# A change to a kernel

A Trainium2 kernel in raw Bass. Each change is traced through the code before it is run; then its result is given, and at the end why.

## The inputs

From the reference program:

~~~python
kernel_name = 'mk_seq_preln_d2_jaxref_r8_0b3ecd'
~~~

The reference program's inputs, by name, type and shape:

~~~text
L0_attn_inputs_q: float32 [1, 1024, 256]
L0_attn_wq: float32 [256, 2048]
L0_attn_bq: float32 [2048]
L0_attn_wk: float32 [256, 512]
L0_attn_bk: float32 [512]
L0_attn_wv: float32 [256, 512]
L0_attn_bv: float32 [512]
L0_attn_wo: float32 [2048, 256]
L0_attn_bo: float32 [256]
L0_ffn_gate_w: float32 [32, 256]
L0_ffn_gate_bias: float32 [32]
L0_ffn_fc1_w: float32 [128, 256]
L0_ffn_fc2_w: float32 [256, 128]
L0_ffn_w1: float32 [32, 128, 128]
L0_ffn_w2: float32 [32, 128, 128]
L0_ffn_shared_up_w: float32 [512, 256]
L0_ffn_shared_down_w: float32 [256, 512]
L1_attn_Wq: float32 [256, 256]
L1_attn_Wk: float32 [256, 256]
L1_attn_Wv: float32 [256, 256]
L1_attn_Wo: float32 [256, 256]
L1_attn_Wg1: float32 [256, 16]
L1_attn_Wg2: float32 [16, 256]
L1_attn_norm_weight: float32 [256]
L1_ffn_wg_router: float32 [32, 256]
L1_ffn_w_gate: float32 [32, 256, 176]
L1_ffn_w_up: float32 [32, 256, 176]
L1_ffn_w_down: float32 [32, 176, 256]
L1_ffn_ws_gate: float32 [256, 352]
L1_ffn_ws_up: float32 [256, 352]
L1_ffn_ws_down: float32 [352, 256]
~~~

## The kernel

This version passes the check below. Parts that the changes do not touch are left out, as marked.

~~~python
import numpy as np
import concourse.bass as bass
from concourse import mybir
from contextlib import ExitStack
F32 = mybir.dt.float32
F32R = mybir.dt.float32r
I32 = mybir.dt.int32
BF16 = mybir.dt.bfloat16
ALU = mybir.AluOpType
ACT = mybir.ActivationFunctionType
AX = mybir.AxisListType
P = 128
# ... lines 13 to 136 left out
def softmax_attention_phase(nc, net):
# ... lines 138 to 166 left out
    with ExitStack() as mem:
        sb = lambda n, s, d=F32: mem.enter_context(nc.sbuf_tensor(f"at_{n}", s, d))
        sem = lambda n: net.ctx.enter_context(nc.semaphore(f"at_{n}"))
# ... lines 170 to 550 left out
EXP0, GROUPS, LAT, INTER, SHARED0 = 32, 4, 128, 128, 512
# ... lines 552 to 562 left out
def squared_relu_experts_phase(nc, net):
    BODY, RAW, RING, ROWS = 8, 4, 4, 2
    SPLIT_LAG, DOWN_LAG, AHEAD = 2, 4, 2
    EARLY = SH0 // 2
    EG = EXP0 // GROUPS
    with ExitStack() as mem:
        sb = lambda n, s, d=F32: mem.enter_context(nc.sbuf_tensor(f"f0_{n}", s, d))
        sem = lambda n: net.ctx.enter_context(nc.semaphore(f"f0_{n}"))
        ps, xn_h, xn_l = net.ps, net.xn_h, net.xn_l
        xn = sb("xn", [P, DC, T])
        gate, gate_bias = sb("gate", [P, DC, EXP0]), sb("gate_bias", [P, EXP0])
# ... lines 574 to 582 left out
        score, biased = sb("score", [P, TT, EXP0]), sb("biased", [P, TT, EXP0])
        best, found = sb("best", [P, TT, GROUPS, 8]), sb("found", [P, TT, EXP0])
        g_score, g_out = sb("g_score", [P, TT, GROUPS + 6]), sb("g_out", [P, TT, GROUPS + 6])
        g_best, g_take = sb("g_best", [P, TT, 8]), sb("g_take", [P, TT, 8])
        cw, total = sb("cw", [P, TT, EXP0]), sb("total", [P, TT])
        cw_t = sb("cw_t", [EXP0, T])
# ... lines 589 to 596 left out
        e_high, e_split = sem("e_high"), sem("e_split")
# ... lines 598 to 608 left out
        def steps(eng, loop_end, last, step):
            for n in range(BODY):
                step(0, n)
            with eng.Fori(1, loop_end) as it:
                for r in range(BODY):
                    step(it, r)
            for n in range(loop_end * BODY, last):
                step(*divmod(n, BODY))
        def known(it, r, low, high=EXP0 + BODY):
            return not isinstance(it, int) or low <= it * BODY + r < high
        with nc.Block() as block:
            @block.sync
            def _(sp):
                sp.dma_start(gate[:, :, :], net.dram["gate0"]).then_inc(consts, 16)
                sp.dma_start(gate_bias[:, :], net.dram["gate_bias"].partition_broadcast(P)).then_inc(consts, 16)
                def load_expert(it, r):
                    n = it * BODY + r
                    if known(it, r, RAW):
                        sp.wait_ge(e_split, n - RAW + 1)
                    sp.dma_start(e_raw[:, r % RAW, :, :], net.dram["we0"][n]).then_inc(e_loaded[r % RAW], 16)
                def load_row(it, r):
                    n = it * BODY + r
                    if known(it, r, ROWS):
# ... lines 632 to 642 left out
                def step(it, r):
                    load_row(it, r)
                    if known(it, r, 0, EXP0 - RAW):
                        load_expert(it, r + RAW)
                steps(sp, EXP0 // BODY - 1, EXP0, step)
            @block.tensor
            def _(pe):
# ... lines 650 to 663 left out
                for i in range(TT):
                    for c in range(DC):
                        last = nc.tensor.matmul(ps[:, 6, i * EXP0:(i + 1) * EXP0], xn[:, c, i * P:(i + 1) * P],
# ... lines 667 to 675 left out
                for i in range(TT):
                    last = nc.tensor.transpose(ps[0:EXP0, 6 + i // 4, (i % 4) * P:(i % 4 + 1) * P], cw[:, i, :], net.ident[:, :])
# ... lines 678 to 691 left out
                def step(it, r):
                    n = it * BODY + r
                    if known(it, r, 0, EXP0):
                        pe.wait_ge(e_split, n + 1)
# ... lines 696 to 703 left out
                    if known(it, r, DOWN_LAG):
# ... lines 705 to 707 left out
                        final = n == EXP0 - 1 + DOWN_LAG if isinstance(it, int) else False
                        if first:
                            pe.wait_ge(shared_added, 1)
                        for b in range(NB):
                            cols = slice(b * BANK, (b + 1) * BANK)
                            last = product(nc, ps[:, 4 + b, :], e_h[:, m, 1, :], e_l[:, m, 1, :], a_h[:, m % RING, cols],
                                           a_l[:, m % RING, cols], first, final)
                        last.then_inc(down_done, 1)
                steps(pe, EXP0 // BODY, EXP0 + DOWN_LAG, step)
                pe.wait_ge(squared, SH0 + EXP0)
                pe.wait_ge(lat_split, 2)
                for i in range(TT):
                    toks = slice(i * P, (i + 1) * P)
                    last = product(nc, tokens_of(ps[:, 0:4, :], i), lat_h[:, toks], lat_l[:, toks], w_h[:, FC2:RAW0],
                                   w_l[:, FC2:RAW0], True, True)
                    if i % 2:
                        last.then_inc(y_full, 1)
            @block.scalar
            def _(act_e):
                act_e.wait_ge(net.raw_loaded, 16 * len(PIECES0))
                for _, at, end in PIECES0:
                    nc.scalar.activation(w_h[:, at:end], w[:, at:end], ACT.Copy).then_inc(w_high, 1)
                norm.scalar(act_e)
                def high_weights(it, r):
                    act_e.wait_ge(e_loaded[r % RAW], 16 * (it * (BODY // RAW) + r // RAW) + 16)
                    if known(it, r, BODY):
                        act_e.wait_ge(down_done, it * BODY + (r - BODY + 1))
                    nc.scalar.activation(e_h[:, r % BODY, :, :], e_raw[:, r % RAW, :, :], ACT.Copy).then_inc(e_high, 1)
                act_e.wait_ge(slot_full, 1)
                nc.scalar.activation(blocks(lat_h[:, :]), slot(0), ACT.Copy).then_inc(lat_high, 1)
                act_e.wait_ge(logits, 1)
                nc.scalar.activation(score[:, :, :], ps[:, 6, 0:TT * EXP0].rearrange("p (i e) -> p i e", e=EXP0),
                                     ACT.Sigmoid).then_inc(scored, 1)
                def relu_slot(n, k):
                    act_e.wait_ge(slot_full, n + 2)
                    if not isinstance(n, int) or n >= 2:
                        act_e.wait_ge(squared, n - 1)
                    nc.scalar.activation(blocks(relu[:, k % 2, :]), slot(1 + k), ACT.Relu).then_inc(relued, 1)
                def high_shared(k):
                    act_e.wait_ge(squared, k + 1)
                    nc.scalar.activation(s_h[:, k, :], act[:, k % RING, :], ACT.Copy).then_inc(act_high, 1)
                for r in range(AHEAD):
                    high_weights(0, r)
                for k in range(SH0):
                    relu_slot(k, k)
                    if k < EARLY:
                        act_e.wait_ge(relued, k + 1)
                        nc.scalar.activation(act[:, k % RING, :], relu[:, k % 2, :], ACT.Square).then_inc(squared, 1)
                    elif k == EARLY:
                        continue
                    else:
                        high_shared(k - 1)
                    high_shared(k)
                def step(it, r):
                    n = it * BODY + r
                    if known(it, r, 0, EXP0):
                        relu_slot(n + SH0, r + SH0)
                    if known(it, r, 0, EXP0 - AHEAD):
                        high_weights(it, r + AHEAD)
                    if known(it, r, SPLIT_LAG):
                        m = (r - SPLIT_LAG) % RING
                        act_e.wait_ge(weighed, n - SPLIT_LAG + 1)
                        if known(it, r, SPLIT_LAG + RING):
                            act_e.wait_ge(down_done, n - SPLIT_LAG - RING + 1)
                        nc.scalar.activation(a_h[:, m, :], act[:, m, :], ACT.Copy).then_inc(act_high, 1)
                steps(act_e, EXP0 // BODY - 1, EXP0 + SPLIT_LAG, step)
                act_e.wait_ge(down_done, EXP0)
                nc.scalar.activation(blocks(lat_h[:, :]), ps[:, 4:6, :], ACT.Copy).then_inc(lat_high, 1)
            @block.gpsimd
            def _(pool):
                nc.gpsimd.memset(g_score[:, :, :], -BIG).then_inc(consts, 1)
                nc.gpsimd.memset(g_take[:, :, :], -BIG).then_inc(consts, 1)
                for k, (_, at, end) in enumerate(PIECES0):
                    pool.wait_ge(w_high, k + 1)
                    nc.gpsimd.tensor_tensor(w_l[:, at:end], w[:, at:end], w_h[:, at:end].bitcast(F32), ALU.subtract)\
                        .then_inc(w_split, 1)
                for k in range(EARLY):
                    pool.wait_ge(act_high, k + 1)
                    nc.gpsimd.tensor_tensor(s_l[:, k, :], act[:, k % RING, :], s_h[:, k, :].bitcast(F32),
                                            ALU.subtract).then_inc(early_split, 1)
# ... lines 788 to 793 stand in the diff
            @block.vector
            def _(dve):
                links = [0]
                def link(ins):
                    ins.then_inc(chain, 1)
                    links[0] += 1
                    dve.wait_ge(chain, links[0])
                norm.vector(dve)
                dve.wait_ge(consts, 34)
                dve.wait_ge(lat_high, 1)
                nc.vector.tensor_tensor(blocks(lat_l[:, :]), slot(0), blocks(lat_h[:, :]).bitcast(F32),
                                        ALU.subtract).then_inc(lat_split, 1)
                dve.wait_ge(scored, 1)
                link(nc.vector.tensor_tensor(biased[:, :, :], score[:, :, :],
                                             gate_bias[:, :].unsqueeze(1).broadcast_to([P, TT, EXP0]), ALU.add))
                for i in range(TT):
                    for g in range(GROUPS):
                        last = nc.vector.max(best[:, i, g, :], biased[:, i, g * EG:(g + 1) * EG])
                link(last)
                def square(n, k):
                    if not isinstance(n, int) or n >= RING:
                        if isinstance(n, int) and n - RING < EARLY:
                            dve.wait_ge(early_split, n - RING + 1)
                        else:
                            dve.wait_ge(act_split, n - RING + 1 - EARLY)
                    dve.wait_ge(relued, n + 1)
                    nc.vector.scalar_tensor_tensor(blocks(act[:, k % RING, :]), slot(1 + k), 0.0, blocks(relu[:, k % 2, :]),
                                                   ALU.max, ALU.mult).then_inc(squared, 1)
                link(nc.vector.tensor_tensor(g_score[:, :, 0:GROUPS], best[:, :, :, 0], best[:, :, :, 1], ALU.add))
                for i in range(TT):
                    last = nc.vector.max(g_best[:, i, :], g_score[:, i, 0:8])
                link(last)
                link(nc.vector.tensor_copy(g_take[:, :, 0:2], g_best[:, :, 0:2]))
                for i in range(TT):
                    last = nc.vector.match_replace(g_out[:, i, :], g_take[:, i, :], g_score[:, i, :], TAKEN)
                link(last)
                link(nc.vector.tensor_scalar(g_out[:, :, :], g_out[:, :, :], TAKEN, None, ALU.is_equal))
                link(nc.vector.tensor_scalar(g_out[:, :, :], g_out[:, :, :], 1.0, BIG, ALU.subtract, ALU.mult))
                link(nc.vector.tensor_tensor(biased[:, :, :].rearrange("p i (g e) -> p i g e", g=GROUPS),
                                             biased[:, :, :].rearrange("p i (g e) -> p i g e", g=GROUPS),
                                             g_out[:, :, 0:GROUPS].unsqueeze(3).broadcast_to([P, TT, GROUPS, EG]), ALU.add))
                for i in range(TT):
                    last = nc.vector.max(g_best[:, i, :], biased[:, i, :])
                link(last)
                for i in range(TT):
                    last = nc.vector.match_replace(found[:, i, :], g_best[:, i, :], biased[:, i, :], TAKEN)
                link(last)
                link(nc.vector.scalar_tensor_tensor(cw[:, :, :], found[:, :, :], TAKEN, score[:, :, :], ALU.is_equal, ALU.mult))
                link(nc.vector.tensor_reduce(total[:, :], cw[:, :, :], AX.X, ALU.add))
                link(nc.vector.reciprocal(total[:, :], total[:, :]))
                nc.vector.scalar_tensor_tensor(cw[:, :, :], cw[:, :, :], ROUTED_SCALE,
                                               total[:, :].unsqueeze(2).broadcast_to([P, TT, EXP0]), ALU.mult, ALU.mult)\
                    .then_inc(routed, 1)
                def low_weights(it, r):
                    dve.wait_ge(e_high, it * BODY + r + 1)
                    nc.vector.tensor_tensor(e_l[:, r % BODY, :, :], e_raw[:, r % RAW, :, :], e_h[:, r % BODY, :, :].bitcast(F32),
                                            ALU.subtract).then_inc(e_split, 1)
                for r in range(AHEAD):
                    low_weights(0, r)
                square(2, 2)
                dve.wait_ge(cw_turned, 1)
                nc.vector.tensor_copy(blocks(cw_t[:, :]), ps[0:EXP0, 6:8, :]).then_inc(cw_copied, 1)
                square(3, 3)
                for k in range(EARLY, SH0):
                    dve.wait_ge(act_high, k + 1)
                    nc.vector.tensor_tensor(s_l[:, k, :], act[:, k % RING, :], s_h[:, k, :].bitcast(F32),
                                            ALU.subtract).then_inc(act_split, 1)
                def step(it, r):
# ... lines 862 to 874 stand in the diff
                        add_to_x(nc, net, half * TT // 2, ps[:, 4 + 2 * half:6 + 2 * half, :]).then_inc(shared_added, 1)
                steps(dve, EXP0 // BODY - 1, EXP0 + SPLIT_LAG, step)
                dve.wait_ge(lat_high, 2)
                nc.vector.tensor_tensor(blocks(lat_l[:, :]), ps[:, 4:6, :], blocks(lat_h[:, :]).bitcast(F32),
                                        ALU.subtract).then_inc(lat_split, 1)
                dve.wait_ge(shared_added, NB)
                add_pairs(nc, net, dve, ps[:, 0:4, :], y_full, y_added, range(TT // 2), 0)
H1, HD, CHUNK = 16, 16, 128
ROPE_BASE, RMS_EPS = 10000.0, 1e-6
def decay_tables():
    half = HD // 2
    theta = ROPE_BASE ** (-2.0 * np.arange(half, dtype=np.float32) / HD)
    angle = (np.arange(T, dtype=np.float32)[:, None] * theta.astype(np.float32)[None, :]).astype(np.float32)
    cos, sin = np.cos(angle), np.sin(angle)
    by_tile = lambda a: a.reshape(TT, P, -1).transpose(1, 0, 2)
    log_lam = -(2.0 ** (-8.0 * (np.arange(H1, dtype=np.float32) + 1.0) / H1))
    at = np.arange(CHUNK, dtype=np.float32)
    diff = at[None, :] - at[:, None]
    decay = np.where(diff[:, None, :] >= 0, np.exp(np.minimum(log_lam[None, :, None] * diff[:, None, :], 0)), 0)
    head = np.arange(P) // HD
    return {
        "cos": by_tile(np.concatenate([cos, cos], 1)), "sin": by_tile(np.concatenate([-sin, sin], 1)),
        "decay": decay,
        "decay_q": np.exp(log_lam[None, :] * (at[:, None] + 1)),
        "decay_k": np.exp(log_lam[None, :] * (CHUNK - 1 - at[:, None])),
        "lam_c": np.exp(log_lam.reshape(DC, P // HD)[:, head].T * CHUNK),
        "same_head": (head[:, None] == head[None, :]) * 1.0,
        "in_pair": (head[:, None] % 2 == np.arange(2)[None, :]) * 1.0,
    }
QK, VG = 2 * D, D + HD
W1 = QK + VG
RAW1 = DC * (W1 + D)
def load_linear_weights(sp, net):
    sp.dma_start(net.raw[:, 0:DC * W1].rearrange("p (c n) -> p c n", c=DC), net.dram["w1a"]).then_inc(net.raw_loaded, 16)
    sp.dma_start(net.raw[:, DC * W1:RAW1].rearrange("p (c n) -> p c n", c=DC), net.dram["wo1"]).then_inc(net.raw_loaded, 16)
def linear_attention_phase(nc, net):
    W = W1
    PAIRS = P // 32
    with ExitStack() as mem:
        sb = lambda n, s, d=F32: mem.enter_context(nc.sbuf_tensor(f"la_{n}", s, d))
        sem = lambda n: net.ctx.enter_context(nc.semaphore(f"la_{n}"))
        ps, xn_h, xn_l = net.ps, net.xn_h, net.xn_l
        w = net.raw[:, 0:DC * W].rearrange("p (c n) -> p c n", c=DC)
        wo = net.raw[:, DC * W:RAW1].rearrange("p (c n) -> p c n", c=DC)
        w_h, w_l = sb("w_h", [P, DC, W], F32R), sb("w_l", [P, DC, W], F32R)
        wo_h, wo_l = sb("wo_h", [P, DC, D], F32R), sb("wo_l", [P, DC, D], F32R)
        wg2, weight = sb("wg2", [HD, D]), sb("weight", [P, DC])
        cos, sin = sb("cos", [P, TT, HD]), sb("sin", [P, TT, HD])
        decay = sb("decay", [P, H1, CHUNK])
        decay_q, decay_k = sb("decay_q", [P, H1]), sb("decay_k", [P, H1])
        lam_c, same_head, in_pair = sb("lam_c", [P, DC]), sb("same_head", [P, P]), sb("in_pair", [P, 2])
        act = sb("act", [P, 2, QK])
        by_cos, by_sin = sb("by_cos", [P, 2, QK]), sb("by_sin", [P, 2, QK])
        rot = sb("rot", [P, 2, QK])
        v = sb("v", [P, TT, D])
        kd = sb("kd", [P, 4, D])
        q_t = sb("q_t", [P, 4, DC, P])
        qp_h, qp_l = sb("qp_h", [P, 2, DC, 2, P], F32R), sb("qp_l", [P, 2, DC, 2, P], F32R)
        k_h, k_l = sb("k_h", [P, 2, DC, P], F32R), sb("k_l", [P, 2, DC, P], F32R)
        sc = sb("sc", [P, 2, H1, CHUNK])
        state, kv = sb("state", [P, DC, P]), sb("kv", [P, DC, P])
        inter = sb("inter", [P, 2, D])
        o, gate, sq = sb("o", [P, TT, D]), sb("gate", [P, TT, D]), sb("sq", [P, TT, D])
        g1_t = sb("g1_t", [HD, T])
        ms, rms, root = sb("ms", [P, TT, H1]), sb("rms", [P, TT, H1]), sb("root", [P, 2, TT * H1])
        o_h, o_l = sb("o_h", [P, DC, T], F32R), sb("o_l", [P, DC, T], F32R)
        consts = sem("consts")
        w_high, w_split = sem("w_high"), sem("w_split")
        projected, act_done, v_done = sem("projected"), sem("act_done"), sem("v_done")
        cos_done, sin_done, rotated, kd_done = sem("cos_done"), sem("sin_done"), sem("rotated"), sem("kd_done")
        turned, t_high, t_split = sem("turned"), sem("t_high"), sem("t_split")
        sc_full, sc_done = sem("sc_full"), sem("sc_done")
        out_full, decayed, state_done = sem("out_full"), sem("decayed"), sem("state_done")
        inter_done, o_done = sem("inter_done"), sem("o_done")
        g1_full, g1_copied, gate_full, gate_done = sem("g1_full"), sem("g1_copied"), sem("gate_full"), sem("gate_done")
        gated, squares, scaled, chain = sem("gated"), sem("squares"), sem("scaled"), sem("chain")
        o_turned, o_high, o_split = sem("o_turned"), sem("o_high"), sem("o_split")
        y_full, y_added = sem("y_full"), sem("y_added")
        norm = Norm(nc, net, "n2", mem, xc=sq[:, :, :])
        SCORE_BANKS = [5, 6, 7, 4]
# ... lines 955 to 1249 left out
def silu_experts_phase(nc, net, out):
    BODY, RAW, RING, WRING = 4, 2, 2, 4
    AHEAD = 2
# ... lines 1253 to 1255 left out
    with ExitStack() as mem:
        sb = lambda n, s, d=F32: mem.enter_context(nc.sbuf_tensor(f"f1_{n}", s, d))
        sem = lambda n: net.ctx.enter_context(nc.semaphore(f"f1_{n}"))
        ps, xn_h, xn_l = net.ps, net.xn_h, net.xn_l
        router, before = sb("router", [P, DC, EXP1]), sb("before", [P, P])
# ... lines 1261 to 1286 left out
        e_high, e_split = sem("e_high"), sem("e_split")
# ... lines 1288 to 1294 left out
        def steps(eng, loop_end, last, step):
            for n in range(BODY):
                step(0, n)
            with eng.Fori(1, loop_end) as it:
                for r in range(BODY):
                    step(it, r)
            for n in range(loop_end * BODY, last):
                step(*divmod(n, BODY))
        def known(it, r, low, high=TILES1 + BODY):
            return not isinstance(it, int) or low <= it * BODY + r < high
        with nc.Block() as block:
            @block.sync
            def _(sp):
                sp.dma_start(router[:, :, :], net.dram["router"]).then_inc(consts, 16)
                sp.dma_start(before[:, :], net.dram["before"]).then_inc(consts, 16)
                def load_weights(it, r):
                    n = it * BODY + r
                    if known(it, r, RAW):
                        sp.wait_ge(e_split, n - RAW + 1)
                    sp.dma_start(e_raw[:, r % RAW, :], net.dram["we1"][n]).then_inc(e_loaded[r % RAW], 16)
                def load_row(it, r):
                    n = it * BODY + r
                    if known(it, r, RING):
# ... lines 1318 to 1326 left out
                def step(it, r):
                    load_row(it, r)
                    if known(it, r, 0, TILES1 - RAW):
                        load_weights(it, r + RAW)
                steps(sp, TILES1 // BODY - 1, TILES1, step)
# ... lines 1332 to 1337 left out
            def _(pe):
# ... lines 1339 to 1396 left out
                def step(it, r):
# ... lines 1398 to 1401 left out
                    if known(it, r, 0, TILES1):
                        pe.wait_ge(e_split, n + 1)
# ... lines 1404 to 1407 left out
                    if known(it, r, 1):
# ... lines 1409 to 1412 left out
                steps(pe, TILES1 // BODY, TILES1 + 1, step)
# ... lines 1414 to 1422 left out
            def _(act_e):
                def high_weights(it, r):
                    act_e.wait_ge(e_loaded[r % RAW], 16 * (it * (BODY // RAW) + r // RAW) + 16)
                    if known(it, r, WRING):
# ... lines 1427 to 1446 left out
                def step(it, r):
                    n = it * BODY + r
                    if known(it, r, 1):
                        m = (r - 1) % RING
                        act_e.wait_ge(weighed, n)
                        if known(it, r, 1 + RING):
                            act_e.wait_ge(down_done, n - RING + SH1)
                        nc.scalar.activation(a_h[:, m, :], act[:, m, :], ACT.Copy).then_inc(act_high, 1)
                    if known(it, r, 0, TILES1):
                        silu_gate(n + SH1, r, P)
                    if known(it, r, 0, TILES1 - AHEAD):
                        high_weights(it, r + AHEAD)
                steps(act_e, TILES1 // BODY - 1, TILES1 + 1, step)
# ... lines 1460 to 1463 left out
            def _(pool):
# ... lines 1465 to 1470 left out
                def low_weights(it, r):
                    pool.wait_ge(e_high, it * BODY + r + 1)
                    nc.gpsimd.tensor_tensor(e_l[:, r % WRING, :], e_raw[:, r % RAW, :], e_h[:, r % WRING, :].bitcast(F32),
                                            ALU.subtract).then_inc(e_split, 1)
                for r in range(AHEAD):
                    low_weights(0, r)
# ... lines 1477 to 1480 left out
                def step(it, r):
                    n = it * BODY + r
                    if known(it, r, 0, TILES1 - AHEAD):
                        low_weights(it, r + AHEAD)
                    if known(it, r, 0, TILES1):
# ... lines 1486 to 1489 left out
                steps(pool, TILES1 // BODY - 1, TILES1, step)
            @block.vector
            def _(dve):
# ... lines 1493 to 1538 left out
                def step(it, r):
                    n = it * BODY + r
                    if known(it, r, 1):
# ... lines 1542 to 1545 left out
                    if known(it, r, 0, TILES1):
                        times(n + SH1, r, P)
                steps(dve, TILES1 // BODY, TILES1 + 1, step)
# ... lines 1549 to 1554 left out
def program(nc, dram, out, upto=99):
    net = Net()
    net.dram = dram
    with ExitStack() as ctx:
# ... lines 1559 to 1567 left out
        net.cw_dram = [nc.dram_tensor(f"cw{n}", (EXP0, T), F32, kind="Internal").ap() for n in range(1)]
# ... lines 1569 to 1619 left out
~~~

## The check

Each version is built for the chip and then run in the instruction-level simulator with its race detector on. The run must end, and the outputs must be finite and agree with the reference within bounds. A version can fail by a data race, a semaphore race, a deadlock, NaN or inf, wrong values, a read of memory that it has not written, or a refusal by the build. The simulator fills memory that was never written with NaN and refuses most reads of bytes that still belong to an earlier tile. The race detector takes semaphore waits and drains, with what follows from them, as order. Queue order serves between TensorE's matmuls and transposes, except in the row-tile case below; on another engine it does not order a compute instruction's write after an earlier compute instruction's read, whatever the distance. It also counts as data races, when nothing orders them, two engines on one PSUM bank and 32-partition quadrant, reads included; two matmuls from different row tiles of one tiling mode into one bank and quadrant; and two Pool instructions in which different Q7 cores both read or both write the same 16 partitions, the cores being counted from each operand's start partition. A wait on an engine's compute instruction covers its earlier compute instructions. Most reads of SBUF or PSUM bytes last written under another tensor's name are refused, padding included.

## Change 1, to the kernel above

~~~diff
--- before.py
+++ after.py
@@ -788,6 +788,8 @@
                 def step(it, r):
                     pool.wait_ge(row_loaded[r % ROWS], 16 * (it * (BODY // ROWS) + r // ROWS) + 16)
                     pool.wait_ge(squared, it * BODY + r + SH0 + 1)
+                    if known(it, r, 0, EXP0 - AHEAD):
+                        pool.wait_ge(e_split, it * BODY + r + AHEAD + 1)
                     nc.gpsimd.tensor_tensor(act[:, r % RING, :], act[:, r % RING, :], cw_row[:, r % ROWS, :],
                                             ALU.mult).then_inc(weighed, 1)
                 steps(pool, EXP0 // BODY, EXP0, step)
@@ -862,13 +864,13 @@
                     n = it * BODY + r
                     if known(it, r, 0, EXP0):
                         square(n + SH0, r + SH0)
-                    if known(it, r, 0, EXP0 - AHEAD):
-                        low_weights(it, r + AHEAD)
                     if known(it, r, SPLIT_LAG):
                         m = (r - SPLIT_LAG) % RING
                         dve.wait_ge(act_high, n - SPLIT_LAG + 1 + SH0)
                         nc.vector.tensor_tensor(a_l[:, m, :], act[:, m, :], a_h[:, m, :].bitcast(F32),
                                                 ALU.subtract).then_inc(act_split, 1)
+                    if known(it, r, 0, EXP0 - AHEAD):
+                        low_weights(it, r + AHEAD)
                     if isinstance(it, int) and n in (2, 4):
                         half = n // 2 - 1
                         dve.wait_ge(shared_full, (half + 1) * TT // 4)
~~~

### Trace

1. The diff, in order.
 - Pool `step`: adds `if known(it, r, 0, EXP0 - AHEAD): pool.wait_ge(e_split, it * BODY + r + AHEAD + 1)` before the multiply into `act[:, r % RING, :]`. It touches `e_split` only.
 - Vector `step`: `low_weights(it, r + AHEAD)` moves below the SPLIT_LAG block. It touches `e_l`, `e_raw`, `e_h`, `e_high`, `e_split`, and on the other side `a_l`, `act`, `a_h`, `act_high`, `act_split`. No operand, shape or index changes.

2. Constants: `EXP0` = 32, `BODY` = 8, `AHEAD` = 2, `SPLIT_LAG` = 2, `RING` = 4. `SH0` is defined in unseen lines; the printed `square(2, 2)` and `square(3, 3)` together with `EARLY = SH0 // 2` fit SH0 = 4 and EARLY = 2.

3. Pool's first trip, n = 0: it needs e_split >= 3. Vector issues `low_weights(0, 0)` and `low_weights(0, 1)` before its loop, giving 2. Its step 0 does square(4), skips the SPLIT_LAG block because `known(0, 0, 2)` is false, and then low_weights for tile 2. That waits for e_high >= 3, which ScalarE supplies in its own step 0 through `high_weights(it, r + AHEAD)`. ScalarE's SPLIT_LAG block is not active at n = 0, so nothing there waits on Pool. The third increment arrives.

4. Could the new order close a cycle in a middle trip? Take n = 10. Vector reaches low_weights(12) only after `dve.wait_ge(act_high, n - SPLIT_LAG + 1 + SH0)`, the copy for expert 8. ScalarE makes that copy after weighed >= 9, which is Pool's step 8. Pool's step 8 needs e_split >= 11, given by Vector's step 8, two steps back. ScalarE has issued high_weights(12) before that copy in the same step, under down_done >= 5, the down product of expert 4. PE issues that in step 8 after e_split >= 9. Every dependence points to an earlier trip, so no cycle forms here.

5. Does the moved subtract lose protection for `e_l`? Tile 12 writes slot 4, previously tile 4. `low_weights` still waits on e_high >= 13, and ScalarE issued that copy after down_done >= 5, so the order still follows. The SPLIT_LAG read of `act` keeps its act_high wait, and `square(n + SH0)` keeps `act_split >= n - 1`. Before square at step n, the increments are 2 shared and n - 2 routed, so the count reaches n. Both protections stand.

6. Pool's last trips. `steps(pool, EXP0 // BODY, EXP0, step)` runs n = 0..7 unrolled, then `eng.Fori(1, 4)`, covering n = 8..31; `range(32, 32)` is empty. Inside the loop `it` is not a Python int, and `known` begins `not isinstance(it, int) or ...`, so it returns True for every r. The bound EXP0 - AHEAD = 30 has no effect there. The waits for it = 3 are therefore:
 - r = 5, n = 29: e_split >= 32.
 - r = 6, n = 30: e_split >= 33.
 - r = 7, n = 31: e_split >= 34.

7. Can e_split reach 33? Vector runs `steps(dve, EXP0 // BODY - 1, EXP0 + SPLIT_LAG, step)`: n = 0..7, the loop for n = 8..23, then n = 24..33 with integers. In that tail `known(it, r, 0, 30)` admits n = 24..29 and rejects 30..33. The increments are 2 ahead plus 30, which is 32. This agrees with the 32 tiles and with PE's largest wait, `pe.wait_ge(e_split, n + 1)` = 32. The only printed increment of this semaphore is in `low_weights`. So 33 is never reached.

8. What hangs behind it: Pool stops at n = 30 with weighed = 30. ScalarE's copy for expert 30, in step 32, waits for `weighed` >= 31, so act_high stalls. Vector's step 32 then stalls on act_high, and ScalarE's final `act_e.wait_ge(down_done, EXP0)` cannot pass because expert 30 never gets its split input. No other engine can raise e_split, so no schedule escapes. The Trainium skill's page on debugging hangs names exactly this cause, an unsatisfiable semaphore wait.

9. Other places: e_split is incremented only by Vector, so the new wait mixes no increments from different engines. No new memory access exists, and step 5 found the protections of the moved subtract standing, so a race from the change is not seen before the stall.

10. Forecast: the one fault found is certain on every schedule. Pool's dynamic loop waits for e_split 33 when only 32 increments exist, so the run should stop in a deadlock near the end of the routed experts.

Verdict before the run: it deadlocks (chance of passing: 2 in 100).

### Result

The version deadlocked.

~~~text
DeadlockException: Deadlock detected!
simulate(): machine quiescent with 33 timeline(s) still parked — deadlock:
  core 0 I-5357: parked on SemWait { wait: SyncWait { sync_type: semaphore, id: 168, ant_name: Some("f0_act_split"), wait_mode: sem_ge_imm, wait_value: Some(33), wait_reg: None }, receive_overhead_ns: 29 }
  core 0 I-5702: parked on SemWait { wait: SyncWait { sync_type: semaphore, id: 165, ant_name: Some("f0_weighed"), wait_mode: sem_ge_imm, wait_value: Some(31), wait_reg: None }, receive_overhead_ns: 4 }
  core 0 I-5833: parked on SemWait { wait: SyncWait { sync_type: semaphore, id: 159, ant_name: Some("f0_e_split"), wait_mode: sem_ge_reg, wait_value: None, wait_reg: Some("Pool_tmp_5811") }, receive_overhead_ns: 35 }
  core 0 I-6191: parked on SemWait { wait: SyncWait { sync_type: semaphore,
~~~

## Trying a fix

Steps 6 to 8 found this. `Pool_tmp_5811` is the register count of Pool's `f0_e_split` wait (33); `f0_weighed` 31 belongs to ScalarE's copy for expert 30, and `f0_act_split` 33 likely to a left-out PE line. The fourth entry is cut.

~~~diff
--- before.py
+++ after.py
@@ -793,5 +793,5 @@
                     nc.gpsimd.tensor_tensor(act[:, r % RING, :], act[:, r % RING, :], cw_row[:, r % ROWS, :],
                                             ALU.mult).then_inc(weighed, 1)
-                steps(pool, EXP0 // BODY, EXP0, step)
+                steps(pool, EXP0 // BODY - 1, EXP0, step)
             @block.vector
             def _(dve):
~~~

Pool's dynamic loop now covers n = 8 to 23, and n = 24 to 31 run with integers, so `known` drops the wait at 30 and 31. The largest wait is 32, at n = 29, which Vector's 32 increments meet. Each multiply still runs once, with the same `row_loaded` and `squared` counts. The moved subtract keeps its `e_high` wait. The remaining risk is an order that left-out PE or sync lines need. Chance of passing: 93 in 100.

The patched version passed the check.

The run confirms that the count was the fault and that the reordered Vector body completes in the simulator; the patched version was not run on a chip. The patch cures the hang and gives up no part of the change: the added wait holds for n = 0 to 29, and at n = 30 and 31 the tile two ahead does not exist, so no subtract is left to wait for. The owner of the wait on `f0_act_split` stays a guess at a left-out line.

## Why change 1 failed

The rule comes from the code: a wait may not exceed the increments that exist, and a guard that opens with `not isinstance(it, int)` bounds only integer trips. Before the change Pool's body held no guarded line, so its loop could run to the last tile; Vector's guarded `low_weights` already had the shorter loop. A chip would hang as well; the hang page lists unsatisfiable semaphore waits among the usual causes.

The trace in hindsight. Steps 6 and 7 decided it. One sentence of step 4 is too broad: "Every dependence points to an earlier trip" leaves out that Vector's step 10 waits for ScalarE's copies of the same step 10; its conclusion that no cycle forms there held in the runs. Step 2 inferred SH0 = 4 and EARLY = 2 because the definition is left out; if the parked wait on `f0_act_split` is the one for expert 30, its count agrees, being 31 routed increments plus SH0 - EARLY = 2. Step 8's chain is borne out by the message. The doubt of step 4, whether the reordered Vector body closes an earlier cycle, is settled for the simulator: the patched version keeps that order and ran to the end.

To carry over. When a guarded wait is added to a loop body shared by unrolled and register-indexed trips, check that this engine's dynamic range ends before the guard's bound, because the guard is true for every dynamic trip; then compare the last wait with the total of increments.
